# Gated cross-attention, dequantized feed-forward, second attention and routed low-rank adapters

A Trainium2 kernel in raw Bass, and a series of changes to it. Each change is traced through the code, then its result is given.

The kernel runs eight groups of four heads over 8 blocks of 128 tokens, and then a tail of feed-forward, second attention and expert adapters. In each group 16 weight chunks pass through the eight slots of `stage`: SP loads pairs, the scalar engine writes the high part of each chunk with `w_hi`, and the pool engine subtracts it to get the low part with `w_lo`. The tensor engine multiplies high and low parts into PSUM banks, and the scalar and vector engines empty these banks. Counting semaphores order the engines: `s_stage` for loads, `s_whi` and `s_wlo` for splits, `s_unit` for finished products, and named ones for the tail. The first group splits its chunks in the order of `SPLITS_FIRST`, the later groups in that of `SPLITS_LOOP`.

## The inputs

The reference program's inputs, by name, type and shape:

~~~text
x: float32 [8, 128, 512]
ctx_4096: float32 [8, 128, 512]
mask_BxSxS2_bk0: bool [8, 128, 128]
g_xattn: float32 [2]
g_ffn: float32 [2]
L0_xattn_position_bias: float32 [32, 128, 128]
L0_xattn_ln_weight: float32 [512]
L0_xattn_w_q: float32 [4096, 512]
L0_xattn_w_k: float32 [4096, 512]
L0_xattn_w_v: float32 [4096, 512]
L0_xattn_w_out: float32 [512, 4096]
L0_ffn_qweight: int32 [64, 512]
L0_ffn_qzeros: int32 [4, 64]
L0_ffn_scales: float32 [4, 512]
L0_ffn_bias: float32 [512]
L1_xattn_Wq_w: float32 [512, 512]
L1_xattn_Wq_b: float32 [512]
L1_xattn_Wk_w: float32 [512, 512]
L1_xattn_Wk_b: float32 [512]
L1_xattn_fn_w: float32 [512]
L1_xattn_qn_w: float32 [512]
L1_xattn_kn_w: float32 [512]
L1_ffn_base_W: float32 [512, 512]
L1_ffn_base_b: float32 [512]
L1_ffn_router_W: float32 [15, 512]
L1_ffn_router_b: float32 [15]
L1_ffn_A: float32 [8, 16, 512]
L1_ffn_B: float32 [8, 512, 16]
L1_ffn_expert_map: int32 [15]
~~~

## The kernel

This version passes the check below. Parts that the changes do not touch are left out, as marked.

~~~python
from contextlib import ExitStack
import concourse.bass as bass
from concourse import mybir
import numpy as np
P = 128
B = 8
D = 512
KC = D // P
TOK = B * P
HEADS = 32
GH = 4
GROUPS = HEADS // GH
NEXP = 8
RANK = 16
ER = NEXP * RANK
ROUT = 2 * NEXP - 1
RAW = 256
LORA_SCALE = 2.0
EPS_LN = 1e-5
EPS_RMS0 = 1e-5
EPS_RMS1 = 1e-6
MASKED = -1e30
CHUNKS = ["k0", "q0", "v0", "v1", "v2", "v3", "k1", "q1", "o0", "o1", "o2", "o3", "k2", "q2", "k3", "q3"]
NCH = len(CHUNKS)
SPLITS_LOOP = CHUNKS
SPLITS_FIRST = ["k0", "v0", "v1", "v2", "v3", "q0"] + CHUNKS[6:]
SLOTS = 8
VALUES = [f"v{b}" for b in range(B)]
LATER = ([f"{t}{h}{s}" for h in range(1, GH) for t in "kq" for s in "ab"]
         + [f"o{b}" for b in range(B)] + [f"p{b}" for b in range(B)])
UNITS_FIRST = ["k0a", "k0b"] + VALUES + ["q0a", "q0b"] + LATER
UNITS_LOOP = ["k0a", "k0b", "q0a", "q0b"] + VALUES + LATER
NUNIT = len(UNITS_LOOP)
RING = 4
DVE_UNITS = [u for u in UNITS_LOOP if u[0] in "op"]
NACT = NUNIT - len(DVE_UNITS)
PASSES = ((0, 0), (0, 1), (1, 0))
def build(nc, a, out):
    fp32, fp32r, i32, u8 = mybir.dt.float32, mybir.dt.float32r, mybir.dt.int32, mybir.dt.uint8
    ALU, ACT, AX = mybir.AluOpType, mybir.ActivationFunctionType, mybir.AxisListType.X
# ... lines 41 to 95 left out
    HB = B // 2
# ... lines 97 to 104 left out
    R_FFN, R_BQ, R_BASE = range(3)
# ... lines 106 to 149 left out
    with ctx:
        bank = [ctx.enter_context(nc.psum_tensor(f"bank{i}", [P, D], fp32)) for i in range(8)]
        def sem(name):
            return ctx.enter_context(nc.semaphore(name))
# ... lines 154 to 156 left out
        s_var = sem("rms_steps")
        s_cin = [sem(f"ctx_in{b}") for b in range(B)]
        s_xin = [sem(f"x_in{q}") for q in range(2)]
        s_min = sem("mask_in")
        s_bias = sem("bias_in")
        s_stage = [sem(f"stage_in{i}") for i in range(SLOTS // 2)]
        s_d = sem("dve_prep")
        s_a = sem("act_prep")
        s_g = sem("pool_prep")
        s_cT = sem("ctx_transposed")
        s_xT = sem("x_transposed")
        s_css = sem("ctx_squares")
        s_chi = sem("ctx_hi")
        s_clo = sem("ctx_lo")
        s_xhi = sem("x_hi")
        s_xlo = sem("x_lo")
        s_mneg = sem("maskneg_done")
        s_h = sem("layernorm_x")
        s_xr = sem("rmsnorm_x")
# ... lines 176 to 210 left out
        S = {n: sem(f"t_{n}") for n in names}
        WEIGHTS = ("key", "ffn", "qry", "base", "ra")
# ... lines 213 to 221 left out
        s_cs = sem("t_ctx_in")
        s_bm1 = sem("t_bm_in")
        s_prep = sem("t_tables")
        s_quant = sem("t_dequant_steps")
        HALVES = [range(0, HB), range(HB, B)]
        part = lambda q: slice(q * HB, q * HB + HB)
        slot = lambda u, n: (u % 2, 2 + u % 2, u % HB)[n]
        ra_bank = (2, 3, 6, 7, 6, 7, 6, 7)
        base_bank = (2, 3, 0, 1)
        LAST = GROUPS - 1
        last_proj = GROUPS * NUNIT + un[f"q{GH - 1}b"] + 1
        last_unit = (GROUPS + 1) * NUNIT
        x1_done = lambda u: (LAST + 1) * len(DVE_UNITS) + dx[f"p{u}"] + 1
        def wchunk(n, c):
            if n == "ra":
                raw = stage[:, 0:2, :].rearrange("p a (b n) -> p (a b) n", b=2)[:, c, :]
                return raw, wra[:, 0, c, :], wra[:, 1, c, :]
            slot = {"key": 0, "ffn": KC, "qry": 0, "base": KC}[n]
            w = {"key": wt_a, "ffn": wt_f, "qry": wt_q, "base": wt_b}[n]
            return stage[:, slot + c, :], w[:, 0, c, :], w[:, 1, c, :]
        with nc.Block() as block:
            @block.sync
            def _(sp):
                def load(pair, slot):
                    sp.dma_start(stage[:, 2 * slot:2 * slot + 2, :], a["w0"][pair, :, :, :]).then_inc(s_stage[slot], 16)
                sp.dma_start(ident[:, :], a["ident"]).then_inc(s_ident, 16)
                for b in range(0, B, 2):
                    sp.dma_start(craw[:, b, :], a["ctx"][:, b, :]).then_inc(s_cin[b], 16)
                for j in range(1, 3):
                    load(j, j)
                for q in range(2):
                    sp.dma_start(xraw[:, 4 * q:4 * q + 4, :], a["x"][:, 4 * q:4 * q + 4, :]).then_inc(s_xin[q], 16)
                sp.dma_start(stage[:, 1, :], a["w0"][0, :, 1, :]).then_inc(s_stage[0], 16)
                sp.dma_start(masku[:, :, :], a["mask"]).then_inc(s_min, 16)
                load(3, 3)
                sp.dma_start(bias[:, :, :], a["bias"][0, :, :, :]).then_inc(s_bias, 16)
                def refill(g, first):
                    for j in ((1, 2, 0) + tuple(range(3, NCH // 2)) if first else range(NCH // 2)):
                        sp.wait_ge(s_wlo, g * NCH + max(wx_of[first][c] for c in CHUNKS[2 * j:2 * j + 2]) + 1)
                        load(g * (NCH // 2) + (j + ahead), j % ahead)
                    sp.wait_ge(s_bm, g * GH + GH)
                    sp.dma_start(bias[:, :, :], a["bias"][g + 1, :, :, :]).then_inc(s_bias, 16)
                refill(0, True)
                sp.dma_start(qw[:, :], a["qw"]).then_inc(s_dq, 16)
                sp.dma_start(zq[:, :], a["zq"]).then_inc(s_dq, 16)
                sp.dma_start(scl[:, :], a["scl"]).then_inc(s_dq, 16)
                sp.dma_start(rb[:, :], a["rb"].partition_broadcast(P)).then_inc(s_small, 16)
                sp.dma_start(emap_i[:, :], a["emap"].partition_broadcast(P)).then_inc(s_small, 16)
                sp.dma_start(experts8[:, :], a["consts"][ROUT * ROUT:].partition_broadcast(P)).then_inc(s_small, 16)
                with nc.allow_non_contiguous_dma("a column of 512 weights"):
                    sp.dma_start(fncol[:, :], a["fnw"].rearrange("(c p) -> p c", p=P)).then_inc(s_small, 16)
                with sp.Fori(1, GROUPS - 1) as g:
                    refill(g, False)
                for j in range(NCH // 2 - ahead):
                    sp.wait_ge(s_wlo, LAST * NCH + 2 * j + 2)
                    load(LAST * (NCH // 2) + j + ahead, j % ahead)
                sp.wait_ge(s_wlo, LAST * NCH + ix["o3"] + 1)
                sp.dma_start(stage[:, 0:KC, :], a["w_key"]).then_inc(s_raw["key"], 16)
                sp.wait_ge(s_s, GROUPS * 2 * GH)
                sp.wait_ge(s_raw["ffn"], KC)
                sp.dma_start(rows[:, :, :], a["rows"].partition_broadcast(P)).then_inc(s_rows, 16)
                sp.dma_start(bkr[:, :], a["bk"].partition_broadcast(P)).then_inc(s_bk, 16)
                sp.dma_start(fnw[:, :], a["fnw"].partition_broadcast(P)).then_inc(s_fnw, 16)
                sp.wait_ge(s_tlo["key"], KC)
                sp.dma_start(stage[:, 0:KC, :], a["w_qry"]).then_inc(s_raw["qry"], 16)
                sp.wait_ge(s_pv, GROUPS * 2 * GH)
                sp.dma_start(cs[:, :, :], a["ctx"]).then_inc(s_cs, 16)
                sp.wait_ge(s_tlo["ffn"], KC)
                sp.dma_start(stage[:, KC:2 * KC, :], a["w_base"]).then_inc(s_raw["base"], 16)
                sp.wait_ge(s_tlo["qry"], KC)
                sp.dma_start(stage[:, 0:2, :].rearrange("p a (b n) -> p (a b) n", b=2), a["w_ra"]).then_inc(s_raw["ra"], 16)
                sp.dma_start(wbm, a["w_bm"]).then_inc(s_bm1, 16)
                for u in range(B):
                    sp.wait_ge(S["x4"], u + 1)
                    sp.dma_start(out[u, :, :], acc[:, u, :]).then_inc(s_out, 16)
                sp.wait_ge(s_out, 16 * B)
            @block.gpsimd
            def _(pool):
                pool.memset(mhalf[:, :], -0.5).then_inc(s_g, 1)
                pool.wait_ge(s_g, 1)
                def w_lo(g, c, first=False):
                    i = ix[c]
                    kind, h = c[0], int(c[1])
                    src = stage[:, i % SLOTS, :]
                    if kind in "qk":
                        w = wq if kind == "q" else wk
                        hi, lo = (w[:, s, :, :].rearrange("p c d -> p (c d)") for s in (0, 1))
                    else:
                        hi, lo = wvo[:, 0, h, :], wvo[:, 1, h, :]
                    pool.wait_ge(s_whi, g * NCH + wx_of[first][c] + 1)
                    pool.tensor_tensor(lo, src, hi.bitcast(fp32), ALU.subtract).then_inc(s_wlo, 1)
                def biasmask(g, h):
                    if h == 0:
                        pool.wait_ge(s_bias, g * 16 + 16)
                    pool.wait_ge(s_sadd, g * 2 * GH + max(2 * h, 1))
                    pool.tensor_tensor(bm[:, h % 2, :, :], maskneg[:, :, :],
                                       bias[:, h:h + 1, :].to_broadcast([P, B, P]), ALU.add).then_inc(s_bm, 1)
                def rest(g):
                    for c in ("k1", "q1", "o0", "o1", "o2", "o3"):
                        w_lo(g, c)
                    biasmask(g, 1)
                    w_lo(g, "k2")
                    w_lo(g, "q2")
                    biasmask(g, 2)
                    w_lo(g, "k3")
                    w_lo(g, "q3")
                    biasmask(g, 3)
                values = ("v0", "v1", "v2", "v3")
                for c in ("k0",) + values:
                    w_lo(0, c, True)
                pool.wait_ge(s_d, 2 * B + 1)
                pool.tensor_tensor(rstd[:, :], vsum[:, :], mhalf[:, :], ALU.pow).then_inc(s_g, 1)
                pool.wait_ge(s_d, 2 * B + 2)
                pool.tensor_tensor(rrms[:, :], msq[:, :], mhalf[:, :], ALU.pow).then_inc(s_g, 1)
                pool.wait_ge(s_css, B)
                pool.tensor_scalar(kms[:, :], kss[:, :], 1.0 / D, EPS_RMS1, ALU.mult, ALU.add).then_inc(s_g, 1)
                pool.wait_ge(s_g, 4)
                pool.tensor_tensor(krr[:, :], kms[:, :], mhalf[:, :], ALU.pow).then_inc(s_g, 1)
                pool.wait_ge(s_mneg, 1)
                pool.wait_ge(s_xr, B)
                w_lo(0, "q0", True)
                biasmask(0, 0)
                rest(0)
                def group(g):
                    w_lo(g, "k0")
                    w_lo(g, "q0")
                    biasmask(g, 0)
                    for c in values:
                        w_lo(g, c)
                    rest(g)
                with pool.Fori(1, LAST) as g:
                    group(g)
                group(LAST)
                def split_lo(n, c):
                    raw, hi, lo = wchunk(n, c)
                    pool.wait_ge(s_thi[n], c + 1)
                    pool.tensor_tensor(lo, raw, hi.bitcast(fp32), ALU.subtract).then_inc(s_tlo[n], 1)
                def norm(u, n):
                    one = slice(u, u + 1)
                    pool.wait_ge(S[f"ag{n}"], u + 1)
                    pool.tensor_scalar(ve1[:, one], mv1[:, u, 1:2], EPS_LN, None, ALU.add).then_inc(S[f"ve{n}"], 1)
                    pool.wait_ge(S[f"ve{n}"], u + 1)
                    pool.tensor_tensor(rs1[:, one], ve1[:, one], mhalf[:, 0:1], ALU.pow).then_inc(S[f"rs{n}"], 1)
                    pool.wait_ge(S[f"rs{n}"], u + 1)
                    pool.tensor_scalar(nmr[:, one], mv1[:, u, 0:1], rs1[:, one], -1.0, ALU.mult, ALU.mult).then_inc(S[f"nr{n}"], 1)
                def key_root(u):
                    one = slice(u, u + 1)
                    pool.wait_ge(S["k_ss"], u + 1)
                    pool.tensor_scalar(k2ms[:, one], k2ss[:, one], 1.0 / D, EPS_RMS1, ALU.mult, ALU.add).then_inc(S["k_ms"], 1)
                    pool.wait_ge(S["k_ms"], u + 1)
                    pool.tensor_tensor(k2rr[:, one], k2ms[:, one], mhalf[:, 0:1], ALU.pow).then_inc(S["k_rr"], 1)
                def query_root(u):
                    one = slice(u, u + 1)
                    pool.wait_ge(S["q_ss"], u + 1)
                    pool.tensor_scalar(qms[:, one], qss[:, one], D * EPS_RMS1, None, ALU.add).then_inc(S["q_ms"], 1)
                    pool.wait_ge(S["q_ms"], u + 1)
                    pool.tensor_tensor(qsc[:, one], qms[:, one], mhalf[:, 0:1], ALU.pow).then_inc(S["q_rr"], 1)
                def add_row(u, row, xn, done):
                    pool.wait_ge(S["rows"], 2)
                    pool.wait_ge(S[xn], u + 1)
                    pool.tensor_tensor(acc[:, u, :], acc[:, u, :], rows[:, row, :], ALU.add).then_inc(S[done], 1)
                def features(u):
                    pool.wait_ge(s_cs, 16)
                    pool.wait_ge(s_fnw, 16)
                    pool.tensor_tensor(cs[:, u, :], cs[:, u, :], fnw[:, :], ALU.mult).then_inc(S["cs"], 1)
                for c in range(KC):
                    split_lo("key", c)
                for c in range(KC):
                    split_lo("ffn", c)
                norm(0, 0)
                norm(1, 0)
                split_lo("qry", 0)
                split_lo("qry", 1)
                key_root(0)
                norm(2, 0)
# ... lines 397 to 433 left out
            def _(act):
# ... lines 435 to 447 left out
                def w_hi(g, c, first):
                    i, un = ix[c], un_of[first]
                    kind, h = c[0], int(c[1])
                    if first and c == "k0":
                        act.wait_ge(s_k0, 16)
                    else:
                        act.wait_ge(s_stage[i // 2 % ahead], g * 32 + 16 * (i // 2 // ahead) + 16)
                    if kind in "qk":
                        last = un[f"{kind}{h - 1}b"] + NUNIT if h else un_of[False][f"{kind}{GH - 1}b"]
                        hi = (wq if kind == "q" else wk)[:, 0, :, :].rearrange("p c d -> p (c d)")
                    else:
                        last = un[f"v{B - 1}"] + NUNIT if kind == "o" else un[f"{'p' if h == GH - 1 else 'o'}{B - 1}"]
                        hi = wvo[:, 0, h, :]
                    act.wait_ge(s_unit, g * NUNIT + last + 1)
                    act.activation(hi, stage[:, i % SLOTS, :], ACT.Copy).then_inc(s_whi, 1)
                def empty(g, u, first):
                    i = un_of[first][u]
                    act.wait_ge(s_unit, g * NUNIT + NUNIT + i + 1)
                    if u[0] == "v":
                        dst = vals[:, int(u[1]), :]
                    else:
                        dst = (qt if u[0] == "q" else kt)[:, half("ab".index(u[2]))]
                    act.activation(dst, bank[i % RING][:, :], ACT.Copy).then_inc(s_aev, 1)
                def exps(g, h, halves):
                    for s in halves:
                        act.wait_ge(s_nmax, g * 2 * GH + 2 * h + s + 1)
                        for b in range(4 * s, 4 * s + 4):
                            act.activation(prob[:, b, :], prob[:, b, :], ACT.Exp, bias=nmax[:, b:b + 1],
                                           accum_out=esum[:, b:b + 1]).then_inc(s_exp, 1)
# ... lines 477 to 485 left out
                def begin():
# ... lines 487 to 501 left out
                    act.wait_ge(s_const, 32)
                    act.activation(tg[:, :], gates[:, :], ACT.Tanh).then_inc(s_a, 1)
                    w_hi(0, "q0", True)
                    w_hi(0, "k1", True)
# ... lines 506 to 523 left out
                def group(g, first, last=False):
                    if first:
                        begin()
                    else:
                        for c in ("k0", "q0", "v0", "v1", "v2", "v3"):
                            w_hi(g, c, first)
                        empty(g, "k0a", first)
                        empty(g, "k0b", first)
                        w_hi(g, "k1", first)
                    if first:
                        for b in range(B):
                            if b >= B - 2:
                                for x in range(4):
                                    x_hi(4 * (b - B + 2) + x)
                            empty(g, f"v{b}", first)
                        empty(g, "q0a", first)
                        empty(g, "q0b", first)
                        w_hi(g, "q1", first)
                        for j in range(GH):
                            w_hi(g, f"o{j}", first)
                        exps(g, 0, range(2))
                    else:
                        empty(g, "q0a", first)
                        empty(g, "q0b", first)
                        w_hi(g, "q1", first)
                        for b in range(B):
                            empty(g, f"v{b}", first)
                            if b in (2, 3):
                                exps(g, 0, [b - 2])
                        for j in range(GH):
                            w_hi(g, f"o{j}", first)
                    for h in range(1, GH):
                        empty(g, f"k{h}a", first)
                        empty(g, f"k{h}b", first)
                        if h < GH - 1:
                            w_hi(g, f"k{h + 1}", first)
                        empty(g, f"q{h}a", first)
                        if last and h == 2:
                            for c in range(KC):
                                key_scaled(c)
                        empty(g, f"q{h}b", first)
                        if h < GH - 1:
                            w_hi(g, f"q{h + 1}", first)
                        ao_hi(g, h - 1)
                        exps(g, h, range(2))
                    if last:
                        for c in range(KC):
                            act.wait_ge(s_scaled, c + 1)
                            split_hi("key", c)
                        for c in range(KC):
                            split_hi("ffn", c)
                    ao_hi(g, GH - 1)
# ... lines 576 to 598 left out
                def key_squares(u):
                    act.wait_ge(S["k_b"], u + 1)
                    if u:
                        act.wait_ge(S["k_ss"], u)
                    act.activation(junk[:, :], kraw[:, u % HB, :], ACT.Square, accum_out=k2ss[:, u:u + 1]).then_inc(S["k_ss"], 1)
                def key_normed(u):
                    act.wait_ge(S["k_rr"], u + 1)
                    act.activation(kraw[:, u % HB, :], kraw[:, u % HB, :], ACT.Copy, scale=k2rr[:, u:u + 1]).then_inc(S["k_n"], 1)
                def query_squares(u):
                    act.wait_ge(S["q_b"], u + 1)
# ... lines 609 to 633 left out
                def weighted_out(q):
                    act.wait_ge(S["hw_T"], q + 1)
                    act.activation(ptw[:, part(q), :], bank[4 + q][:, :].rearrange("p (u e) -> p u e", u=HB),
                                   ACT.Copy).then_inc(S["hw_out"], 1)
# ... lines 638 to 709 left out
                hi(7, 2)
                ra_out(5)
                ra_out(6)
                weighted_out(0)
                ra_out(7)
                router_exp(1)
                weighted_out(1)
            @block.vector
            def _(dve):
                dve.sem_inc(s_dev, len(DVE_UNITS))
                dve.sem_inc(s_sadd, 2)
                dve.sem_inc(s_aolo, 2)
                for b in range(B):
                    dve.wait_ge(s_chi, b + 1)
                    dve.tensor_tensor(ct[:, 1, :, b * P:(b + 1) * P], bank[b][:, :].rearrange("p (c t) -> p c t", c=KC),
                                      ct[:, 0, :, b * P:(b + 1) * P].bitcast(fp32), ALU.subtract).then_inc(s_clo, 1)
                for b in range(B):
                    if b % 4 == 0:
                        dve.wait_ge(s_xin[b // 4], 16)
# ... lines 729 to 732 left out
                dve.wait_ge(s_d, 2 * B)
                dve.tensor_scalar(vsum[:, :], mv[:, :, 1], EPS_LN, None, ALU.add).then_inc(s_d, 1)
                dve.wait_ge(s_min, 16)
                dve.tensor_copy(maskf[:, :, :], masku[:, :, :]).then_inc(s_mf, 1)
                dve.wait_ge(s_g, 2)
                dve.tensor_tensor(msq[:, :], rstd[:, :], rstd[:, :], ALU.mult).then_inc(s_var, 1)
                dve.wait_ge(s_var, 1)
                dve.tensor_tensor(rscale[:, :], msq[:, :], mv[:, :, 1], ALU.mult).then_inc(s_var, 1)
                dve.wait_ge(s_var, 2)
                dve.tensor_scalar(msq[:, :], rscale[:, :], EPS_RMS0, None, ALU.add).then_inc(s_d, 1)
                dve.wait_ge(s_mf, 1)
                dve.tensor_scalar(maskneg[:, :, :], maskf[:, :, :], 1.0, -MASKED, ALU.subtract, ALU.mult).then_inc(s_mneg, 1)
                dve.wait_ge(s_g, 3)
                dve.tensor_tensor(rscale[:, :], rstd[:, :], rrms[:, :], ALU.mult).then_inc(s_var, 1)
                dve.wait_ge(s_css, B)
                dve.wait_ge(s_var, 3)
                for b in range(B):
                    dve.tensor_scalar(xnorm[:, b, :], xraw[:, b, :], mv[:, b, 0:1], rscale[:, b:b + 1],
                                      ALU.subtract, ALU.mult).then_inc(s_xr, 1)
                for b in range(B):
                    dve.wait_ge(s_xhi, b * KC + KC)
                    for c in range(KC):
                        dve.scalar_tensor_tensor(out=xt[:, 1, c, b * P:(b + 1) * P], in0=bank[4 + b % 4][:, c * P:(c + 1) * P],
                                                 scalar=cols[:, 0, c:c + 1],
                                                 in1=xt[:, 0, c, b * P:(b + 1) * P].bitcast(fp32),
                                                 op0=ALU.mult, op1=ALU.subtract).then_inc(s_xlo, 1)
                dve.tensor_reduce(anykey[:, :], maskf[:, :, :], AX, ALU.max).then_inc(s_mf, 1)
                dve.wait_ge(s_a, 1)
                dve.tensor_scalar(rscale[:, :], rstd[:, :], tg[:, 0:1], None, ALU.mult).then_inc(s_var, 1)
                dve.wait_ge(s_var, 4)
                dve.scalar_tensor_tensor(out=vsum[:, :], in0=mv[:, :, 0], scalar=-1.0, in1=rscale[:, :],
                                         op0=ALU.mult, op1=ALU.mult).then_inc(s_var, 1)
                dve.tensor_scalar(msq[:, :], rscale[:, :], 1.0, None, ALU.add).then_inc(s_var, 1)
                dve.wait_ge(s_var, 6)
                for b in range(B):
                    dve.tensor_scalar(acc[:, b, :], xraw[:, b, :], msq[:, b:b + 1], vsum[:, b:b + 1],
                                      ALU.mult, ALU.add).then_inc(s_h, 1)
                dve.wait_ge(s_mf, 2)
                dve.wait_ge(s_h, B)
# ... lines 772 to 809 left out
                def group(g, last):
                    for h in range(GH):
                        softmax_in(g, h)
                        if h == 3:
                            add_out(g, "o0")
                            add_out(g, "o1")
                        softmax_out(g, h, 0)
                        if h == 3:
                            add_out(g, "o2")
                        softmax_out(g, h, 1)
                        if last and h == 0:
                            zeros()
                            router_tables()
                        if last and h in (1, 2):
                            dequant(2 * h - 2)
                        if h == 3:
                            add_out(g, "o3")
                        pt_out(g, h)
                        if last and h in (1, 2):
                            dequant(2 * h - 1)
                        if h == 3:
                            add_out(g, "o4")
                            add_out(g, "o5")
                        ao_lo(g, h)
# ... lines 834 to 862 left out
                def stats1(u, n):
# ... lines 864 to 867 left out
                    if n:
                        dve.wait_ge(S[f"nr{n - 1}"], u + 1)
                    dve.bn_stats(st1[:, u, :], acc[:, u, :]).then_inc(S[f"bn{n}"], 1)
                    dve.wait_ge(S[f"bn{n}"], u + 1)
                    dve.bn_aggr(mv1[:, u, :], st1[:, u, :]).then_inc(S[f"ag{n}"], 1)
                def lo(u, n):
                    dve.wait_ge(S[f"hi{n}"], u + 1)
                    dve.tensor_tensor(tt[:, slot(u, n), 1, :, :], bank[4 + u % 2][:, :].rearrange("p (c t) -> p c t", c=KC),
                                      tt[:, slot(u, n), 0, :, :].bitcast(fp32), ALU.subtract).then_inc(S[f"lo{n}"], 1)
                def key(u):
                    dve.wait_ge(S["k_mm"], u + 1)
                    dve.wait_ge(s_bk, 16)
                    if u >= HB:
                        dve.wait_ge(S["k_T"], u - HB + 1)
                    dve.scalar_tensor_tensor(out=kraw[:, u % HB, :], in0=bank[2 + u % 2][:, :], scalar=krr[:, u:u + 1],
                                             in1=bkr[:, :], op0=ALU.mult, op1=ALU.add).then_inc(S["k_b"], 1)
                def key_out(u):
                    dve.wait_ge(S["k_T"], u + 1)
                    dve.tensor_tensor(kt1[:, u, :, :], bank[6 + u % 2][:, :].rearrange("p (c t) -> p c t", c=KC),
                                      qkcol[:, :].unsqueeze(2).to_broadcast([P, KC, P]), ALU.mult).then_inc(S["k_out"], 1)
                def gated(u, b, scalar, sig, done):
                    dve.wait_ge(S[sig], u + 1)
                    dve.scalar_tensor_tensor(out=acc[:, u, :], in0=bank[b][:, :], scalar=scalar, in1=acc[:, u, :],
                                             op0=ALU.mult, op1=ALU.add).then_inc(S[done], 1)
                def x2(u):
                    dve.wait_ge(S["rsf"], u + 1)
                    gated(u, u % 2, tg[:, 2:3], "y0", "x2")
                def query(u):
                    dve.wait_ge(S["q_mm"], u + 1)
                    if u >= 2:
                        dve.wait_ge(S["q_T"], u - 1)
                        dve.wait_ge(S["q_ss"], u - 1)
                    dve.tensor_tensor(qbr[:, u % 2, :], bank[2 + u % 2][:, :], rows[:, R_BQ, :], ALU.add).then_inc(S["q_b"], 1)
                def scores_max(u):
                    one = slice(u, u + 1)
# ... lines 903 to 906 left out
                    dve.scalar_tensor_tensor(out=nm1[:, one], in0=nm1[:, one], scalar=-1.0, in1=qsc[:, one],
                                             op0=ALU.mult, op1=ALU.mult).then_inc(S["s_neg"], 1)
                def scores_sum(u):
                    one = slice(u, u + 1)
                    dve.wait_ge(S["s_exp"], u + 1)
                    dve.reciprocal(rc1[:, one], es1[:, one]).then_inc(S["s_rc"], 1)
                    dve.wait_ge(S["s_rc"], u + 1)
                    dve.tensor_scalar(rg1[:, one], rc1[:, one], tg[:, 1:2], None, ALU.mult).then_inc(S["s_rg"], 1)
                def x3(u):
                    dve.wait_ge(S["s_rg"], u + 1)
                    gated(u, 1, rg1[:, u:u + 1], "pv", "x3")
                def x4(u):
                    dve.wait_ge(S["rsb"], u + 1)
                    gated(u, base_bank[u % HB], tg[:, 3:4], "o_mm2", "x4")
                def logits(q):
                    us = part(q)
                    bc = [P, HB, ROUT]
                    dve.wait_ge(S["ra_out"], (q + 1) * HB)
                    dve.tensor_tensor(rt[:, 0, us, :], raq[:, us, ER:ER + ROUT], rb[:, :].unsqueeze(1).to_broadcast(bc),
                                      ALU.add).then_inc(S["router"], 1)
                    dve.wait_ge(S["router"], 9 * q + 1)
                    dve.tensor_reduce(nm1[:, us], rt[:, 0, us, :], AX, ALU.max).then_inc(S["router"], 1)
                    dve.wait_ge(S["router"], 9 * q + 2)
                    dve.tensor_tensor(rt[:, 0, us, :], rt[:, 0, us, :], nm1[:, us].unsqueeze(2).to_broadcast(bc),
                                      ALU.subtract).then_inc(S["router"], 1)
                def largest(q):
                    us = part(q)
                    ex = rt[:, 1, us, :]
                    dve.wait_ge(S["lg_exp"], q + 1)
                    dve.tensor_reduce(es1[:, us], ex, AX, ALU.add).then_inc(S["router"], 1)
                    dve.wait_ge(S["router"], 9 * q + 4)
                    dve.reciprocal(rc1[:, us], es1[:, us]).then_inc(S["router"], 1)
                    dve.wait_ge(S["router"], 9 * q + 5)
                    dve.tensor_tensor(ex, ex, rc1[:, us].unsqueeze(2).to_broadcast([P, HB, ROUT]), ALU.mult).then_inc(S["router"], 1)
                    dve.wait_ge(S["router"], 9 * q + 6)
                    for u in HALVES[q]:
                        dve.max(top8[:, u, :], rt[:, 1, u, :]).then_inc(S["top"], 1)
                def adapters(q):
                    us = part(q)
                    for i, u in enumerate(HALVES[q]):
                        dve.wait_ge(S["top"], 2 * HB * q + i + 1)
                        dve.match_replace(rt[:, 3, u, :], top8[:, u, :], rt[:, 1, u, :], 0.0).then_inc(S["top"], 1)
                    dve.wait_ge(S["top"], 2 * HB * q + 2 * HB)
                    dve.tensor_tensor(rt[:, 2, us, :], rt[:, 1, us, :], rt[:, 3, us, :], ALU.subtract).then_inc(S["router"], 1)
                    dve.wait_ge(S["router"], 9 * q + 7)
                    dve.tensor_tensor(wexp[:, :], onehot[:, :, :].unsqueeze(1).to_broadcast([P, HB, NEXP, ROUT]),
                                      rt[:, 2, us, :].unsqueeze(2).to_broadcast([P, HB, NEXP, ROUT]), ALU.mult).then_inc(S["router"], 1)
                    dve.wait_ge(S["router"], 9 * q + 8)
                    dve.tensor_reduce(wsum[:, us, :], wexp[:, :], AX, ALU.add).then_inc(S["router"], 1)
                    dve.wait_ge(S["router"], 9 * q + 9)
                    for u in HALVES[q]:
                        dve.tensor_tensor(hwt[:, u, :].rearrange("p (e r) -> p e r", e=NEXP),
                                          raq[:, u, 0:ER].rearrange("p (e r) -> p e r", e=NEXP),
                                          wsum[:, u, :].unsqueeze(2).to_broadcast([P, NEXP, RANK]), ALU.mult).then_inc(S["hw"], 1)
                with dve.Fori(0, LAST) as g:
                    group(g, False)
# ... lines 963 to 968 left out
                for row, g in ((R_FFN, 2), (R_BASE, 3)):
                    dve.tensor_scalar(rows[:, row, :], rows[:, row, :], tg[:, g:g + 1], None, ALU.mult).then_inc(S["rows"], 1)
                add_out(LAST, "o6")
                add_out(LAST, "o7")
                def x1(u):
                    add_out(LAST, f"p{u}", to=u)
# ... lines 975 to 1037 left out
                lo(3, 2)
                x3(6)
                stats1(6, 2)
                x3(7)
                stats1(7, 2)
                logits(0)
                lo(4, 2)
                largest(0)
                lo(5, 2)
                adapters(0)
                lo(6, 2)
                lo(7, 2)
                x4(0)
                x4(1)
                logits(1)
                x4(2)
                x4(3)
                largest(1)
                adapters(1)
                for u in HALVES[1]:
                    x4(u)
            @block.tensor
            def _(pe):
                pe.sem_inc(s_unit, NUNIT)
                pe.wait_ge(s_ident, 16)
                def context_transposed(b):
                    pe.wait_ge(s_cin[b], 16)
                    for c in range(KC):
                        mm = pe.transpose(bank[b][:, c * P:(c + 1) * P], craw[:, b, c * P:(c + 1) * P], ident[:, :])
                    mm.then_inc(s_cT, 1)
                for b in range(6):
                    context_transposed(b)
                def last_context():
                    for b in (6, 7):
                        context_transposed(b)
                def x_transposed(b):
                    pe.wait_ge(s_xr, b + 1)
                    if b >= 4:
                        pe.wait_ge(s_xlo, (b - 3) * KC)
                    for c in range(KC):
                        mm = pe.transpose(bank[4 + b % 4][:, c * P:(c + 1) * P], xnorm[:, b, c * P:(c + 1) * P], ident[:, :])
                    mm.then_inc(s_xT, 1)
                def bank_free(g, u, first=False):
                    i = un_of[first][u]
                    before = units_of[first][i - RING]
# ... lines 1083 to 1085 left out
                    else:
                        pe.wait_ge(s_aev, g * NACT + ax_of[first][before] + 1)
                def weights(g, c, first=False):
                    pe.wait_ge(s_wlo, g * NCH + wx_of[first][c] + 1)
                def proj(g, kind, h, s, first, midway=None):
# ... lines 1091 to 1150 left out
                def group(g, first, last=False):
                    for s in range(2):
                        if first:
                            pe.wait_ge(s_clo, 4 * s + 4)
                        proj(g, "k", 0, s, first, last_context if first and s == 0 else None)
                    if first:
                        for b in range(B):
                            if b >= B - 2:
                                for x in range(4):
                                    x_transposed(4 * (b - B + 2) + x)
                            value(g, b, first)
                    for s in range(2):
                        if first:
                            pe.wait_ge(s_xlo, (s + 1) * 4 * KC)
                        proj(g, "q", 0, s, first)
                    if first:
                        scores(g, 0, first)
                    else:
                        for b in range(B):
                            value(g, b, first)
                            if b == 0:
                                scores(g, 0, first)
                    for h in range(1, GH):
                        proj(g, "k", h, 0, first)
                        proj(g, "k", h, 1, first)
                        proj(g, "q", h, 0, first)
                        transposes(g, h - 1)
                        proj(g, "q", h, 1, first)
                        attend(g, h - 1, first)
                        scores(g, h, first)
                    for b in range(4):
                        project(g, f"o{b}", [0, 1, 2])
                    transposes(g, GH - 1)
                    for b in (4, 5):
                        project(g, f"o{b}", [0, 1, 2])
                    attend(g, GH - 1, first)
                    for b in (6, 7):
                        project(g, f"o{b}", [0, 1, 2])
                    for b in range(B):
                        project(g, f"p{b}", [GH - 1], b if last and b >= HB else None)
# ... lines 1191 to 1216 left out
                def keys(u):
                    if u == 0:
                        pe.wait_ge(s_tlo["key"], KC)
                    if u < 2:
                        pe.wait_ge(s_dev, x1_done(2 + u))
                    else:
                        pe.wait_ge(S["k_b"], u - 1)
                    multiplied(2 + u % 2, D, lambda i, c: ct[:, i, c, u * P:(u + 1) * P], wt_a, "k_mm")
# ... lines 1225 to 1271 left out
                def attended(u):
# ... lines 1273 to 1276 left out
                    else:
                        pe.wait_ge(S["x2"], B)
                    pe.matmul(bank[1][:, :], ptw[:, u % 2, :], cs[:, u, :], start=True, stop=True).then_inc(S["pv"], 1)
                def adapters(u):
                    if u == 0:
                        pe.wait_ge(s_tlo["ra"], KC)
                    if u < 2:
                        pe.wait_ge(S["q_b"], 7 + u)
                    elif u == 2:
                        pe.wait_ge(S["q_out"], B)
                    elif u == 3:
                        pe.wait_ge(S["p_out"], B)
                    else:
                        pe.wait_ge(S["ra_out"], u - 1)
                    product(u, 2, ra_bank[u], wra, RAW, "ra")
                def base(u):
                    if u == 0:
                        pe.wait_ge(s_tlo["base"], KC)
                    if u < 2:
                        pe.wait_ge(S["ra_out"], u + 1)
                    elif u == 2:
                        pe.wait_ge(S["s_exp"], B)
                    elif u == 3:
                        pe.wait_ge(S["x3"], B)
                    else:
                        pe.wait_ge(S["x4"], u - 3)
                    product(u, 2, base_bank[u % HB], wt_b, D, "o_mm", last=False)
                def weighted_turned(q):
                    pe.wait_ge(S["hw"], (q + 1) * HB)
                    pe.wait_ge(S["lo2"], 7 + q)
                    for i, u in enumerate(HALVES[q]):
                        mm = pe.transpose(bank[4 + q][:, i * P:(i + 1) * P], hwt[:, u, :], ident[:, :])
                    mm.then_inc(S["hw_T"], 1)
                def experts(u):
                    pe.wait_ge(S["hw_out"], u // HB + 1)
                    if u == 0:
                        pe.wait_ge(s_bm1, 16)
                    pe.matmul(bank[base_bank[u % HB]][:, :], ptw[:, u, :], wbm, start=False, stop=True).then_inc(S["o_mm2"], 1)
                keys(0)
                keys(1)
                T(0, 0)
                T(1, 0)
                keys(2)
                for u in range(B):
                    ffn(u)
                    if u < 6:
                        T(u + 2, 0)
                    else:
# ... lines 1325 to 1374 left out
                adapters(6)
                weighted_turned(0)
                adapters(7)
                for u in HALVES[0]:
                    experts(u)
                base(4)
                base(5)
                base(6)
                weighted_turned(1)
                base(7)
                for u in HALVES[1]:
                    experts(u)
def kernel(**inputs):
    import concourse.bacc as _bacc
    from concourse.bass_utils import run_bass_kernel_spmd as _run
    x = {k: np.asarray(v) for k, v in inputs.items()}
    lay = {}
    def head_major(w):
        return w.reshape(HEADS, P, KC, P).transpose(0, 3, 2, 1).reshape(HEADS, P, D)
    wq, wk = head_major(x["L0_xattn_w_q"]), head_major(x["L0_xattn_w_k"])
    wv = x["L0_xattn_w_v"].reshape(GROUPS, GH * P, KC, P).transpose(0, 2, 3, 1)
# ... lines 1396 to 1421 left out
    lay["qw"] = np.tile(x["L0_ffn_qweight"], (2, 1))
    rep = P // 2 // KC
    lay["zq"] = np.tile(np.repeat(x["L0_ffn_qzeros"], rep, axis=0), (2, 1))
    lay["scl"] = np.tile(np.repeat(x["L0_ffn_scales"], rep, axis=0), (2, 1))
    nc = _bacc.Bacc("TRN2", target_bir_lowering=False, num_devices=1)
    arrays, aps = {}, {}
    for k, v in lay.items():
# ... lines 1429 to 1431 left out
        aps[k] = nc.dram_tensor(f"in_{k}", v.shape, dt, kind="ExternalInput").ap()
    out = nc.dram_tensor("out_0", (B, P, D), mybir.dt.float32, kind="ExternalOutput").ap()
# ... lines 1434 to 1437 left out
~~~

## The check

Each version is built for the chip and then run in the instruction-level simulator with its race detector on. The run must end, and the outputs must be finite and agree with the reference within bounds. A version can fail by a data race (a PSUM bank conflict among them), a semaphore race, a deadlock, NaN or inf, wrong values, a read of memory that it has not written, or a refusal by the build. The simulator fills memory that was never written with NaN and refuses most reads of bytes that still belong to an earlier tile.

## Change 1, to the kernel above

~~~diff
--- before.py
+++ after.py
@@ -316,15 +316,22 @@
                     pool.wait_ge(s_sadd, g * 2 * GH + max(2 * h, 1))
                     pool.tensor_tensor(bm[:, h % 2, :, :], maskneg[:, :, :],
                                        bias[:, h:h + 1, :].to_broadcast([P, B, P]), ALU.add).then_inc(s_bm, 1)
-                def rest(g):
-                    for c in ("k1", "q1", "o0", "o1", "o2", "o3"):
-                        w_lo(g, c)
-                    biasmask(g, 1)
-                    w_lo(g, "k2")
-                    w_lo(g, "q2")
+                def rest(g, first=False):
+                    w_lo(g, "k1", first)
+                    w_lo(g, "q1", first)
+                    if first:
+                        pool.wait_ge(s_p, 2)
+                        biasmask(g, 1)
+                        w_lo(g, "k2", first)
+                    for j in range(GH):
+                        w_lo(g, f"o{j}", first)
+                    if not first:
+                        biasmask(g, 1)
+                        w_lo(g, "k2")
+                    w_lo(g, "q2", first)
                     biasmask(g, 2)
-                    w_lo(g, "k3")
-                    w_lo(g, "q3")
+                    w_lo(g, "k3", first)
+                    w_lo(g, "q3", first)
                     biasmask(g, 3)
                 values = ("v0", "v1", "v2", "v3")
                 for c in ("k0",) + values:
@@ -341,7 +348,7 @@
                 pool.wait_ge(s_xr, B)
                 w_lo(0, "q0", True)
                 biasmask(0, 0)
-                rest(0)
+                rest(0, True)
                 def group(g):
                     w_lo(g, "k0")
                     w_lo(g, "q0")
~~~

In the first group, the pool engine's rest now waits on s_p, then runs biasmask for head 1 and subtracts k2 ahead of o0 to o3, with w_lo taking the first-group indices. Two things are to be checked: whether every s_wlo count that weights and refill derive from SPLITS_FIRST covers the chunk it stands for, and whether s_p reaches 2 without needing later pool work.

`refill(0, True)` overwrites a pair of stage slots once `s_wlo` reaches `max(wx_of[first][c] for c in CHUNKS[2 * j:2 * j + 2]) + 1`. `SPLITS_FIRST` is not edited: o0 and o1 stand at 8 and 9, so pair j = 4 waits for 10. `w_lo` raises `s_wlo` once per chunk in pool order, and that order is now k0, v0 to v3, q0, k1, q1, then k2 ninth, o0 tenth and o1 eleventh.

At count 10 the pool has finished o0, and o1 is still to be read from `stage[:, 9 % 8, :]`, slot 1. SP then issues the load of the next group's first pair into slots 0 and 1, and nothing holds that DMA behind o1's subtract. Pair j = 5 repeats the fault later: it waits for 12, and o3 is thirteenth. `weights` for k2 waits for 13, which does cover the ninth split.

`pool.wait_ge(s_p, 2)` stands between q1 and k2 in the pool's queue and puts no wait on SP; the lines that raise `s_p` are left out. `refill` waits on `s_wlo` and `s_bm`, so the tenth increment still belongs to o0, and o1 can be overwritten before or while it is read.

Verdict: it fails with a data race.

Result: the version failed with a data race.

~~~text
RaceCondition: Single-core race (core 0)
WRITE(stage_50) without proper synchronization with prior op READ(stage_50) which is Pool instruction #23, but this WRITE is only synchronized with Pool instructions through #22. The current op is SDMA packets on HWDGE queue of SP (qSPDynamicHW) engines 0,1,2,3,4,5,6,7,8,9,10,11,12,13,14,15 (#17 on engine 0).
Prior Instruction I-350 :  PL TensorTensor wait:S[weights_hi]>=10 out=[dt.float32r@wvo_63_set+2560:[[4096, 128], [1, 512]]] in=[dt.float32@stage_50_set+512:[[4096, 128], [1, 512]], dt.float32@wvo_63_set+512:[[4096, 128], [1, 512]]] op=AluOpType.subtract  update:S[weights_lo]++1
[cut]
~~~

## Change 2, to the kernel above

This one passes the check and is taken as given; a later change starts from it.

~~~diff
--- before.py
+++ after.py
@@ -23,7 +23,7 @@
 CHUNKS = ["k0", "q0", "v0", "v1", "v2", "v3", "k1", "q1", "o0", "o1", "o2", "o3", "k2", "q2", "k3", "q3"]
 NCH = len(CHUNKS)
 SPLITS_LOOP = CHUNKS
-SPLITS_FIRST = ["k0", "v0", "v1", "v2", "v3", "q0"] + CHUNKS[6:]
+SPLITS_FIRST = ["k0", "v0", "v1", "v2", "v3", "q0", "k1", "q1", "k2", "o0", "o1", "o2", "o3", "q2", "k3", "q3"]
 SLOTS = 8
 VALUES = [f"v{b}" for b in range(B)]
 LATER = ([f"{t}{h}{s}" for h in range(1, GH) for t in "kq" for s in "ab"]
@@ -163,6 +163,7 @@
         s_d = sem("dve_prep")
         s_a = sem("act_prep")
         s_g = sem("pool_prep")
+        s_warm = sem("zeros_in")
         s_cT = sem("ctx_transposed")
         s_xT = sem("x_transposed")
         s_css = sem("ctx_squares")
@@ -316,15 +317,22 @@
                     pool.wait_ge(s_sadd, g * 2 * GH + max(2 * h, 1))
                     pool.tensor_tensor(bm[:, h % 2, :, :], maskneg[:, :, :],
                                        bias[:, h:h + 1, :].to_broadcast([P, B, P]), ALU.add).then_inc(s_bm, 1)
-                def rest(g):
-                    for c in ("k1", "q1", "o0", "o1", "o2", "o3"):
-                        w_lo(g, c)
-                    biasmask(g, 1)
-                    w_lo(g, "k2")
-                    w_lo(g, "q2")
+                def rest(g, first=False):
+                    w_lo(g, "k1", first)
+                    w_lo(g, "q1", first)
+                    if first:
+                        pool.wait_ge(s_p, 2)
+                        biasmask(g, 1)
+                        w_lo(g, "k2", first)
+                    for j in range(GH):
+                        w_lo(g, f"o{j}", first)
+                    if not first:
+                        biasmask(g, 1)
+                        w_lo(g, "k2")
+                    w_lo(g, "q2", first)
                     biasmask(g, 2)
-                    w_lo(g, "k3")
-                    w_lo(g, "q3")
+                    w_lo(g, "k3", first)
+                    w_lo(g, "q3", first)
                     biasmask(g, 3)
                 values = ("v0", "v1", "v2", "v3")
                 for c in ("k0",) + values:
@@ -341,7 +349,7 @@
                 pool.wait_ge(s_xr, B)
                 w_lo(0, "q0", True)
                 biasmask(0, 0)
-                rest(0)
+                rest(0, True)
                 def group(g):
                     w_lo(g, "k0")
                     w_lo(g, "q0")
@@ -384,6 +392,7 @@
                     pool.wait_ge(s_cs, 16)
                     pool.wait_ge(s_fnw, 16)
                     pool.tensor_tensor(cs[:, u, :], cs[:, u, :], fnw[:, :], ALU.mult).then_inc(S["cs"], 1)
+                pool.wait_ge(s_p, GROUPS * 2 * GH)
                 for c in range(KC):
                     split_lo("key", c)
                 for c in range(KC):
@@ -539,8 +548,6 @@
                         empty(g, "q0a", first)
                         empty(g, "q0b", first)
                         w_hi(g, "q1", first)
-                        for j in range(GH):
-                            w_hi(g, f"o{j}", first)
                         exps(g, 0, range(2))
                     else:
                         empty(g, "q0a", first)
@@ -557,6 +564,9 @@
                         empty(g, f"k{h}b", first)
                         if h < GH - 1:
                             w_hi(g, f"k{h + 1}", first)
+                        if first and h == 1:
+                            for j in range(GH):
+                                w_hi(g, f"o{j}", first)
                         empty(g, f"q{h}a", first)
                         if last and h == 2:
                             for c in range(KC):
@@ -716,6 +726,7 @@
                 weighted_out(1)
             @block.vector
             def _(dve):
+                dve.memset(qt[:, 0:P], 0.0).then_inc(s_warm, 1)
                 dve.sem_inc(s_dev, len(DVE_UNITS))
                 dve.sem_inc(s_sadd, 2)
                 dve.sem_inc(s_aolo, 2)
@@ -941,13 +952,15 @@
                     dve.wait_ge(S["router"], 9 * q + 6)
                     for u in HALVES[q]:
                         dve.max(top8[:, u, :], rt[:, 1, u, :]).then_inc(S["top"], 1)
-                def adapters(q):
+                def remaining(q):
                     us = part(q)
                     for i, u in enumerate(HALVES[q]):
                         dve.wait_ge(S["top"], 2 * HB * q + i + 1)
                         dve.match_replace(rt[:, 3, u, :], top8[:, u, :], rt[:, 1, u, :], 0.0).then_inc(S["top"], 1)
                     dve.wait_ge(S["top"], 2 * HB * q + 2 * HB)
                     dve.tensor_tensor(rt[:, 2, us, :], rt[:, 1, us, :], rt[:, 3, us, :], ALU.subtract).then_inc(S["router"], 1)
+                def adapters(q):
+                    us = part(q)
                     dve.wait_ge(S["router"], 9 * q + 7)
                     dve.tensor_tensor(wexp[:, :], onehot[:, :, :].unsqueeze(1).to_broadcast([P, HB, NEXP, ROUT]),
                                       rt[:, 2, us, :].unsqueeze(2).to_broadcast([P, HB, NEXP, ROUT]), ALU.mult).then_inc(S["router"], 1)
@@ -1044,8 +1057,9 @@
                 lo(4, 2)
                 largest(0)
                 lo(5, 2)
+                remaining(0)
+                lo(6, 2)
                 adapters(0)
-                lo(6, 2)
                 lo(7, 2)
                 x4(0)
                 x4(1)
@@ -1053,6 +1067,7 @@
                 x4(2)
                 x4(3)
                 largest(1)
+                remaining(1)
                 adapters(1)
                 for u in HALVES[1]:
                     x4(u)
~~~

## Change 3, on top of change 2

~~~diff
--- before.py
+++ after.py
@@ -23,7 +23,7 @@
 CHUNKS = ["k0", "q0", "v0", "v1", "v2", "v3", "k1", "q1", "o0", "o1", "o2", "o3", "k2", "q2", "k3", "q3"]
 NCH = len(CHUNKS)
 SPLITS_LOOP = CHUNKS
-SPLITS_FIRST = ["k0", "v0", "v1", "v2", "v3", "q0", "k1", "q1", "k2", "o0", "o1", "o2", "o3", "q2", "k3", "q3"]
+SPLITS_FIRST = ["k0", "v0", "v1", "v2", "v3", "q0"] + CHUNKS[6:]
 SLOTS = 8
 VALUES = [f"v{b}" for b in range(B)]
 LATER = ([f"{t}{h}{s}" for h in range(1, GH) for t in "kq" for s in "ab"]
@@ -349,7 +349,7 @@
                 pool.wait_ge(s_xr, B)
                 w_lo(0, "q0", True)
                 biasmask(0, 0)
-                rest(0, True)
+                rest(0)
                 def group(g):
                     w_lo(g, "k0")
                     w_lo(g, "q0")
@@ -392,7 +392,6 @@
                     pool.wait_ge(s_cs, 16)
                     pool.wait_ge(s_fnw, 16)
                     pool.tensor_tensor(cs[:, u, :], cs[:, u, :], fnw[:, :], ALU.mult).then_inc(S["cs"], 1)
-                pool.wait_ge(s_p, GROUPS * 2 * GH)
                 for c in range(KC):
                     split_lo("key", c)
                 for c in range(KC):
@@ -548,6 +547,8 @@
                         empty(g, "q0a", first)
                         empty(g, "q0b", first)
                         w_hi(g, "q1", first)
+                        for j in range(GH):
+                            w_hi(g, f"o{j}", first)
                         exps(g, 0, range(2))
                     else:
                         empty(g, "q0a", first)
@@ -564,9 +565,6 @@
                         empty(g, f"k{h}b", first)
                         if h < GH - 1:
                             w_hi(g, f"k{h + 1}", first)
-                        if first and h == 1:
-                            for j in range(GH):
-                                w_hi(g, f"o{j}", first)
                         empty(g, f"q{h}a", first)
                         if last and h == 2:
                             for c in range(KC):
@@ -726,7 +724,6 @@
                 weighted_out(1)
             @block.vector
             def _(dve):
-                dve.memset(qt[:, 0:P], 0.0).then_inc(s_warm, 1)
                 dve.sem_inc(s_dev, len(DVE_UNITS))
                 dve.sem_inc(s_sadd, 2)
                 dve.sem_inc(s_aolo, 2)
@@ -952,15 +949,13 @@
                     dve.wait_ge(S["router"], 9 * q + 6)
                     for u in HALVES[q]:
                         dve.max(top8[:, u, :], rt[:, 1, u, :]).then_inc(S["top"], 1)
-                def remaining(q):
+                def adapters(q):
                     us = part(q)
                     for i, u in enumerate(HALVES[q]):
                         dve.wait_ge(S["top"], 2 * HB * q + i + 1)
                         dve.match_replace(rt[:, 3, u, :], top8[:, u, :], rt[:, 1, u, :], 0.0).then_inc(S["top"], 1)
                     dve.wait_ge(S["top"], 2 * HB * q + 2 * HB)
                     dve.tensor_tensor(rt[:, 2, us, :], rt[:, 1, us, :], rt[:, 3, us, :], ALU.subtract).then_inc(S["router"], 1)
-                def adapters(q):
-                    us = part(q)
                     dve.wait_ge(S["router"], 9 * q + 7)
                     dve.tensor_tensor(wexp[:, :], onehot[:, :, :].unsqueeze(1).to_broadcast([P, HB, NEXP, ROUT]),
                                       rt[:, 2, us, :].unsqueeze(2).to_broadcast([P, HB, NEXP, ROUT]), ALU.mult).then_inc(S["router"], 1)
@@ -1057,9 +1052,8 @@
                 lo(4, 2)
                 largest(0)
                 lo(5, 2)
-                remaining(0)
+                adapters(0)
                 lo(6, 2)
-                adapters(0)
                 lo(7, 2)
                 x4(0)
                 x4(1)
@@ -1067,7 +1061,6 @@
                 x4(2)
                 x4(3)
                 largest(1)
-                remaining(1)
                 adapters(1)
                 for u in HALVES[1]:
                     x4(u)
~~~

The earlier split order, w_hi placement and adapters return, the qt memset and late s_p wait go, while the rewritten rest stays and is called as rest(0). Two things are to be checked: whether rest(0) subtracts chunks in the order that SPLITS_FIRST and w_hi count on s_wlo and s_whi, and whether split_lo for key writes wt_a only after earlier users of that memory finish.

In `rest(0)` the parameter `first` is false, so the pool subtracts k1, q1, o0 to o3, k2, q2, k3, q3, behind k0, v0 to v3 and q0. `SPLITS_FIRST` lists those six and then `CHUNKS[6:]`, which is this order. Inside `rest`, `w_lo` takes the loop's indices, and from entry 6 on both lists agree: o0 is 8 and k2 is 12. The scalar engine issues q0, k1, q1, o0 to o3, then k2 and q2 at h = 1, and k3 and q3 at h = 2. So k2 is thirteenth on `s_whi` and on `s_wlo`, and the wait of 10 in `refill` follows the subtractions of o0 and o1.

`split_lo("key", c)` writes `wt_a[:, 1, c, :]` behind `pool.wait_ge(s_thi[n], c + 1)`, the count for that chunk's high part. `split_hi("key", c)` stands on the scalar queue after `exps` of head 3 in the last group, whose last wait on `s_nmax` is 7 * 8 + 6 + 1 + 1 = 64. The kernel above, which passes, issues the same instructions with the same waits in the same order on the pool, scalar and vector queues, so whatever used the memory of `wt_a` earlier is ordered before these writes here as it is there. `keys(0)` reads `wt_a` behind `pe.wait_ge(s_tlo["key"], KC)`.

Verdict: it passes the check.

Result: the version passed the check.

## Change 4, to the kernel above

~~~diff
--- before.py
+++ after.py
@@ -23,7 +23,7 @@
 CHUNKS = ["k0", "q0", "v0", "v1", "v2", "v3", "k1", "q1", "o0", "o1", "o2", "o3", "k2", "q2", "k3", "q3"]
 NCH = len(CHUNKS)
 SPLITS_LOOP = CHUNKS
-SPLITS_FIRST = ["k0", "v0", "v1", "v2", "v3", "q0"] + CHUNKS[6:]
+SPLITS_FIRST = ["k0", "v0", "v1", "v2", "v3", "q0", "k1", "q1", "k2", "o0", "o1", "o2", "o3", "q2", "k3", "q3"]
 SLOTS = 8
 VALUES = [f"v{b}" for b in range(B)]
 LATER = ([f"{t}{h}{s}" for h in range(1, GH) for t in "kq" for s in "ab"]
@@ -163,6 +163,7 @@
         s_d = sem("dve_prep")
         s_a = sem("act_prep")
         s_g = sem("pool_prep")
+        s_warm = sem("zeros_in")
         s_cT = sem("ctx_transposed")
         s_xT = sem("x_transposed")
         s_css = sem("ctx_squares")
~~~

SPLITS_FIRST now lists k2 ahead of o0 to o3, and a semaphore s_warm is declared; no engine's instruction order is edited. Two things are to be checked: whether the s_wlo count on which weights waits for k2 in the first group implies that k2's low part is written, and whether refill's s_wlo counts imply that both chunks of each stage pair have been read.

`weights` waits with `pe.wait_ge(s_wlo, g * NCH + wx_of[first][c] + 1)`. In `SPLITS_FIRST` k2 now has index 8, so in group 0 the tensor engine passes at 9. The pool still subtracts k0, v0 to v3, q0, and then in `rest(0)` k1, q1, o0, o1, o2, o3, `biasmask(0, 1)`, k2. The ninth increment is therefore o0's and k2's is the thirteenth. `w_lo` inside `rest` uses the loop's indices and waits for `s_whi` at 13 for k2, which agrees with the scalar engine's unedited order.

So at count 9 the tensor engine is free to read k2's low part from `wk[:, 1]`, while three splits and a mask stand in the pool's queue before the subtract that writes it. All k chunks share `wk`, so the place still holds k1's low part.

In `refill` the pair o0, o1 now waits for 11 where 10 suffices, o2, o3 for 13 where 12 suffices, and k2, q2 for 14, the count of q2. Every stage pair has been read by then. The unordered read of `wk` is what breaks.

Verdict: it fails with a data race.

Result: the version failed with a data race.

~~~text
RaceCondition: Single-core race (core 0)
READ(wk_62) without proper synchronization with prior op WRITE(wk_62) which is Pool instruction #25, but this READ is only synchronized with Pool instructions through #20.
Prior Instruction I-353 :  PL TensorTensor wait:S[weights_hi]>=13 out=[dt.float32r@wk_62_set+512:[[1024, 128], [1, 512]]] in=[dt.float32@stage_50_set+2048:[[4096, 128], [1, 512]], dt.float32@wk_62_set:[[1024, 128], [1, 512]]] op=AluOpType.subtract  update:S[weights_lo]++1
Current Instruction I-3309 :  PE Matmult out=[dt.float32@bank0_set:[[512, 128], [1, 512]]] in=[dt.float32r@ct_60_set:[[8192, 128], [1, 512]], dt.float32r@wk_62_set+512:[[1024, 128], [1, 128]]] start_tensor_calc=False stop_tensor_calc=False tile_size=(128, 128) tile_position=(0, 0) 
~~~

## Change 5, to the kernel above

~~~diff
--- before.py
+++ after.py
@@ -23,7 +23,7 @@
 CHUNKS = ["k0", "q0", "v0", "v1", "v2", "v3", "k1", "q1", "o0", "o1", "o2", "o3", "k2", "q2", "k3", "q3"]
 NCH = len(CHUNKS)
 SPLITS_LOOP = CHUNKS
-SPLITS_FIRST = ["k0", "v0", "v1", "v2", "v3", "q0"] + CHUNKS[6:]
+SPLITS_FIRST = ["k0", "v0", "v1", "v2", "v3", "q0", "k1", "q1", "k2", "o0", "o1", "o2", "o3", "q2", "k3", "q3"]
 SLOTS = 8
 VALUES = [f"v{b}" for b in range(B)]
 LATER = ([f"{t}{h}{s}" for h in range(1, GH) for t in "kq" for s in "ab"]
@@ -163,6 +163,7 @@
         s_d = sem("dve_prep")
         s_a = sem("act_prep")
         s_g = sem("pool_prep")
+        s_warm = sem("zeros_in")
         s_cT = sem("ctx_transposed")
         s_xT = sem("x_transposed")
         s_css = sem("ctx_squares")
@@ -539,8 +540,6 @@
                         empty(g, "q0a", first)
                         empty(g, "q0b", first)
                         w_hi(g, "q1", first)
-                        for j in range(GH):
-                            w_hi(g, f"o{j}", first)
                         exps(g, 0, range(2))
                     else:
                         empty(g, "q0a", first)
@@ -557,6 +556,9 @@
                         empty(g, f"k{h}b", first)
                         if h < GH - 1:
                             w_hi(g, f"k{h + 1}", first)
+                        if first and h == 1:
+                            for j in range(GH):
+                                w_hi(g, f"o{j}", first)
                         empty(g, f"q{h}a", first)
                         if last and h == 2:
                             for c in range(KC):
@@ -716,6 +718,7 @@
                 weighted_out(1)
             @block.vector
             def _(dve):
+                dve.memset(qt[:, 0:P], 0.0).then_inc(s_warm, 1)
                 dve.sem_inc(s_dev, len(DVE_UNITS))
                 dve.sem_inc(s_sadd, 2)
                 dve.sem_inc(s_aolo, 2)
@@ -941,13 +944,15 @@
                     dve.wait_ge(S["router"], 9 * q + 6)
                     for u in HALVES[q]:
                         dve.max(top8[:, u, :], rt[:, 1, u, :]).then_inc(S["top"], 1)
-                def adapters(q):
+                def remaining(q):
                     us = part(q)
                     for i, u in enumerate(HALVES[q]):
                         dve.wait_ge(S["top"], 2 * HB * q + i + 1)
                         dve.match_replace(rt[:, 3, u, :], top8[:, u, :], rt[:, 1, u, :], 0.0).then_inc(S["top"], 1)
                     dve.wait_ge(S["top"], 2 * HB * q + 2 * HB)
                     dve.tensor_tensor(rt[:, 2, us, :], rt[:, 1, us, :], rt[:, 3, us, :], ALU.subtract).then_inc(S["router"], 1)
+                def adapters(q):
+                    us = part(q)
                     dve.wait_ge(S["router"], 9 * q + 7)
                     dve.tensor_tensor(wexp[:, :], onehot[:, :, :].unsqueeze(1).to_broadcast([P, HB, NEXP, ROUT]),
                                       rt[:, 2, us, :].unsqueeze(2).to_broadcast([P, HB, NEXP, ROUT]), ALU.mult).then_inc(S["router"], 1)
@@ -1044,8 +1049,9 @@
                 lo(4, 2)
                 largest(0)
                 lo(5, 2)
+                remaining(0)
+                lo(6, 2)
                 adapters(0)
-                lo(6, 2)
                 lo(7, 2)
                 x4(0)
                 x4(1)
@@ -1053,20 +1059,28 @@
                 x4(2)
                 x4(3)
                 largest(1)
+                remaining(1)
                 adapters(1)
                 for u in HALVES[1]:
                     x4(u)
             @block.tensor
             def _(pe):
                 pe.sem_inc(s_unit, NUNIT)
-                pe.wait_ge(s_ident, 16)
+                pe.wait_ge(s_warm, 1)
                 def context_transposed(b):
                     pe.wait_ge(s_cin[b], 16)
                     for c in range(KC):
                         mm = pe.transpose(bank[b][:, c * P:(c + 1) * P], craw[:, b, c * P:(c + 1) * P], ident[:, :])
                     mm.then_inc(s_cT, 1)
+                def warm(n):
+                    for _ in range(n):
+                        pe.matmul(bank[7][:, 0:P], qt[:, 0:P], qt[:, 0:P], start=True, stop=True)
+                warm(10)
+                pe.wait_ge(s_ident, 16)
                 for b in range(6):
                     context_transposed(b)
+                    if b < 4:
+                        warm(2)
                 def last_context():
                     for b in (6, 7):
                         context_transposed(b)
@@ -1381,9 +1395,10 @@
                 base(5)
                 base(6)
                 weighted_turned(1)
+                for u in range(HB, B - 1):
+                    experts(u)
                 base(7)
-                for u in HALVES[1]:
-                    experts(u)
+                experts(7)
 def kernel(**inputs):
     import concourse.bacc as _bacc
     from concourse.bass_utils import run_bass_kernel_spmd as _run
~~~

SPLITS_FIRST and the first group's w_hi calls place k2 ahead of o0 to o3, zero matmuls on qt are added, remaining is separated from adapters, and experts for blocks 4 to 6 precede base(7). Two things are to be checked: whether the pool's rest matches the order that s_whi and s_wlo now count, and whether the warm matmuls on qt and bank[7] are ordered against other accesses.

`rest` is not edited: after k1 and q1 the pool subtracts o0, and `w_lo` there takes the loop's index 8, so it waits for `s_whi` at 9. The scalar engine's eighth split is q1, and its ninth is now k2, because o0 to o3 moved behind `w_hi(g, f"k{h + 1}", first)` at h = 1.

o0 lies in `stage[:, 8 % 8, :]`. In the printed lines only `w_hi` waits on `s_stage`: for o0 it needs `s_stage[0]` at 32, while the first nine splits need it at 16, for q0. SP's reload of slots 0 and 1, issued at `s_wlo` 6, raises it to 32. The pool thus reads slot 0 with no order against that DMA, and the same instruction reads a high part that is not yet o0's. A second fault, `weights` for k2 waiting for `s_wlo` at 9, comes later, since this very subtract raises the ninth count.

The warm matmuls are ordered: `pe.wait_ge(s_warm, 1)` follows the memset, `bank[7]` is next written by `last_context` on the same queue, and the scalar engine rewrites `qt` only behind its waits on `s_cT`, which the tensor engine raises to 8 after these matmuls.

Verdict: it fails with a data race.

Result: the version failed with a data race.

~~~text
RaceCondition: Single-core race (core 0)
READ(stage_50) without proper synchronization with prior op WRITE(stage_50) that updates stage_in0 to 32, but this READ only waited on stage_in0 >= 16. The prior op is SDMA packets on HWDGE queue of SP (qSPDynamicHW) engines 0,1,2,3,4,5,6,7,8,9,10,11,12,13,14,15 (#15 on engine 0).
Prior Instruction I-145 :  SP DMACopy wait:S[weights_lo]>=6 out=[dt.float32@stage_50_set:[[4096, 128], [1, 1024]]] in=[dt.float32@in_w0_set+524288:[[1024, 128], [1, 1024]]] queue=qSPDynamicHW mode=Copy oob_is_err=True cce_op=AluOpType.bypass single_packet=False ant_dge_precooked=True  update:S[stage_in0]+=16
[cut]
~~~
